# Two gated cross-attention layers, each followed by a mixture-of-experts feed-forward

A Trainium2 kernel in raw Bass, and a series of changes to it. Each change is traced through the code, then its result is given.

Each engine runs its own instruction stream, and explicit semaphore counts order every hand-over between engines. PE works through a list of 27 projection jobs into bank `j % 8`, and act or DVE takes each result. Act, DVE and Pool then split queries and keys into three bf16 parts, and DMAs lay these out in a ring of three `qcat`/`kcat` slots. A first pass over the scores finds row maxima, which return as extra rows of `qcat`; in the second pass act writes exponentials into 24 `p_slots`, Pool masks the diagonal blocks, PE multiplies by `v_aug` in groups of four heads, and act and DVE carry the results through `ot_sb` and `o_sb`. Projection, expert routing, the experts and the second layer follow under the same kind of waits.

## The inputs

The reference program's inputs, by name, type and shape:

~~~text
x: float32 [4, 256, 128]
ctx_512: float32 [4, 512, 64]
g_xattn: float32 [2]
g_ffn: float32 [2]
L0_xattn_Wk: float32 [128, 128]
L0_xattn_bk: float32 [128]
L0_xattn_Wq: float32 [128, 128]
L0_xattn_bq: float32 [128]
L0_xattn_Wv: float32 [128, 128]
L0_xattn_bv: float32 [128]
L0_xattn_Wck: float32 [64, 128]
L0_xattn_bck: float32 [128]
L0_xattn_Wcq: float32 [128, 128]
L0_xattn_bcq: float32 [128]
L0_xattn_Wcv: float32 [64, 128]
L0_xattn_bcv: float32 [128]
L0_xattn_Wp: float32 [128, 128]
L0_xattn_bp: float32 [128]
L0_ffn_gate_w: float32 [8, 128]
L0_ffn_wi_gate: float32 [8, 512, 128]
L0_ffn_wi_up: float32 [8, 512, 128]
L0_ffn_wo: float32 [8, 128, 512]
L1_xattn_Wq: float32 [128, 128]
L1_xattn_bq: float32 [128]
L1_xattn_Wk: float32 [64, 128]
L1_xattn_bk: float32 [128]
L1_xattn_Wv: float32 [64, 128]
L1_xattn_bv: float32 [128]
L1_ffn_Wg: float32 [8, 128]
L1_ffn_bg: float32 [8]
L1_ffn_w1: float32 [8, 256, 128]
L1_ffn_w2: float32 [8, 128, 128]
~~~

## The kernel

This version passes the check below. Parts that the changes do not touch are left out, as marked.

~~~python
from contextlib import ExitStack
import concourse.bass as bass
from concourse import mybir
F32 = mybir.dt.float32
BF16 = mybir.dt.bfloat16
U32 = mybir.dt.uint32
ALU = mybir.AluOpType
ACT = mybir.ActivationFunctionType
AX = mybir.AxisListType
P = 128
BANK = 512
EPS = 1e-5
CAPACITY_FACTOR = 1.25
NEG = -1.0e30
Q_PART = (0, 0, 0, 1, 1, 2)
K_PART = (0, 1, 2, 0, 1, 0)
B_Q, B_CQ, B_K = range(3)
def flamingo_gated_kernel(nc, a, out):
    B, S, D = a["x"].shape
    SC, DC = a["ctx_512"].shape[1:]
    H = 16
    HD = D // H
    SCALE = float(HD) ** -0.5
    NT = B * S // P
    QT = S // P
    NC = B * SC // P
    CT = SC // P
    TOK = B * S
    E = a["L0_ffn_gate_w"].shape[0]
    NF0 = a["L0_ffn_wi_gate"].shape[1] // P
    NF1 = a["L1_ffn_w1"].shape[1] // 2 // P
    CAPACITY = max(int(TOK / E * CAPACITY_FACTOR), 1)
    assert D == P and QT == 2 and CT == 4 and NF1 == 1 and NF0 == 4 and E == 8 and HD == 8
    PAIR, PAR = H // 2, 2
    ROWS = HD * len(Q_PART)
    ROWS_M = ROWS + 3
    QW = 2 * S
    KW = S + SC
    XW = QW + KW
    HA = HD + 1
    QUAD = 4
    NPT = 2 * 3 * QUAD
    RING = 3
    ctx = ExitStack()
    with ctx:
        def sb(name, shape, dt=F32):
            return ctx.enter_context(nc.sbuf_tensor(name, shape, dt))
        def sem(name):
            return ctx.enter_context(nc.semaphore(name))
# ... lines 50 to 85 left out
        h_t = sb("h_t", [P, TOK])
        c_t = sb("c_t", [DC + 1, NC * P])
        qk = sb("qk", [P, 2, XW])
        qk_r = sb("qk_r", [P, 2, XW])
        parts = sb("parts", [P, B, 3, XW], BF16)
        qcat = sb("qcat", [P, RING, PAR, PAIR, QW], BF16)
        kcat = sb("kcat", [P, RING, PAIR, KW], BF16)
        v_aug = sb("v_aug", [P, NT + NC, H, HA])
        N_P_PARTS = RING * 3 * XW // (2 * BANK)
        N_P_MORE = NPT - 2 * (2 * XW // BANK) - N_P_PARTS
        p_more = sb("p_more", [P, N_P_MORE * BANK])
        p_slots = [x.rearrange("p (s n) -> p s n", n=BANK)[:, i, :]
                   for x, m in ((qk[:, :, :].rearrange("p s n -> p (s n)"), 2 * XW // BANK),
                                (qk_r[:, :, :].rearrange("p s n -> p (s n)"), 2 * XW // BANK),
                                (parts[:, 0:RING].rearrange("p b c n -> p (b c n)")[:, 0:N_P_PARTS * 2 * BANK]
                                 .bitcast(F32), N_P_PARTS),
                                (p_more[:, :], N_P_MORE)) for i in range(m)]
# ... lines 103 to 106 left out
        nmax_t = sb("nmax_t", [2 * PAR * 3 * PAIR // 2, 2, S], BF16)
        o_sb = sb("o_sb", [P, 2, 2 * QT, QUAD, HA])
        o_rec = sb("o_rec", [P, 2, 2 * QT, QUAD])
        o_n = sb("o_n", [P, 2, 2 * QT, QUAD, HD])
        y_sb, y_t = h_sb, h_t
        x1_sb = sb("x1_sb", [P, NT, D])
        c_sb = x1_sb[:, :, :].rearrange("p t (u d) -> p (t u) d", d=DC)
        lg = sb("lg", [P, NT, E])
        top = sb("top", [P, NT, 8])
# ... lines 116 to 125 left out
        NRAW = 2
        def q_place(slot, first, n):
            return qcat[:, slot].rearrange("p a b n -> p (a b n)").bitcast(F32)[:, first:first + n]
        def k_place(slot, first, n):
            return kcat[:, slot].rearrange("p b n -> p (b n)").bitcast(F32)[:, first:first + n]
# ... lines 131 to 143 left out
        psum = ctx.enter_context(nc.psum_tensor("psum", [P, 8 * BANK], F32))
        def bank(i, n=1):
            return psum[:, i * BANK:(i + n) * BANK]
        in_x = sem("in_x")
        in_ctx = sem("in_ctx")
        in_w = sem("in_w")
        in_late = sem("in_late")
        consts = sem("consts")
        zero_in = [sem(f"zero_in{n}") for n in range(RING)]
        ones_in = [sem(f"ones_in{n}") for n in range(RING)]
        perm_in = sem("perm_in")
        tanh_in = sem("tanh_in")
        stats_in = [sem(f"stats_in{i}") for i in range(4)]
        rstd_in = [sem(f"rstd_in{i}") for i in range(4)]
        h_in = [sem(f"h_in{i}") for i in range(4)]
        job_done = sem("job_done")
        job_act = sem("job_act")
        job_dve = sem("job_dve")
        high_in = sem("high_in")
        rest_in = sem("rest_in")
        mid_in = sem("mid_in")
        parts_in = sem("parts_in")
        cat_in = [sem(f"cat_in{n}") for n in range(B)]
        cat_pool = sem("cat_pool")
        s1_full = sem("s1_full")
        s1_free = sem("s1_free")
        split_in = sem("split_in")
        mrow_in = [sem(f"mrow_in{n}") for n in range(2 * B)]
        s2_full = sem("s2_full")
        p_in = sem("p_in")
        masked = sem("masked")
        pv_done = sem("pv_done")
        ot_in = sem("ot_in")
        o_full = sem("o_full")
        o_clear = sem("o_clear")
# ... lines 179 to 215 left out
        p1t_full = sem("p1t_full")
        p1t_in = sem("p1t_in")
        o1_full = sem("o1_full")
        stored = sem("stored")
        dve_step = sem("dve_step")
        act_step = sem("act_step")
        pool_step = sem("pool_step")
        def linker(eng, s):
            count = [0]
            def link(ins):
                count[0] += 1
                ins.then_inc(s, 1)
                eng.wait_ge(s, count[0])
            return link
        jobs = [("ct", i, "act") for i in range(NC // 4)] + [("bias", 0, "act")]
        for b in range(B):
            jobs += [("xt", b // 2, "dve")] * (b % 2 == 0)
            jobs += [("q", b, "act"), ("k", b, "act"), ("ck", b, "act"), ("v", b, "act"), ("cv", b, "act")]
        def job_at(kind, index):
            return [j for j, (k, i, _) in enumerate(jobs) if (k, i) == (kind, index)][0]
        def taken_count(j):
            return sum(e == jobs[j][2] for _, _, e in jobs[:j + 1])
        def wait_taken(eng, j):
            eng.wait_ge(job_dve if jobs[j][2] == "dve" else job_act, taken_count(j))
        NPART = 2 * B
        PP = PAIR // 2
        def units_of(part):
            first = PP * (part % 2)
            u = [("cross", part, t, pair) for t in range(QT) for pair in range(first, first + PP)]
            u += [("late", part, 1, g) for g in range(first // 2, (first + PP) // 2)]
            return u + [("early", part, 0, first // 4)]
        TURN_LAG = 3
        N1 = len(units_of(0))
        pass1 = []
# ... lines 250 to 255 left out
        turn_at = {u[1]: i for i, u in enumerate(pass1) if u[0] == "turn"}
        split_after = {b: max(i for i, u in enumerate(pass1) if u[0] != "turn" and u[1] == b)
                       for b in range(NPART)}
        LEAD = N1 + 9
        def pass1_before(head):
            return min(len(pass1), LEAD + -(-head * (N1 + 1) // (H // 2)))
        NHEAD = B * H
        def q_cols(kind):
            return kind * S
        def k_cols(kind):
            return kind * S
        NHT = TOK // BANK
        TPH = BANK // P
        def expert_weights(layer, e):
            if layer == 0:
                return [a["L0_ffn_wi_gate"][e].rearrange("(n f) d -> f n d", f=P),
                        a["L0_ffn_wi_up"][e].rearrange("(n f) d -> f n d", f=P),
                        a["L0_ffn_wo"][e].rearrange("d (n f) -> d n f", f=P)]
            return [a["L1_ffn_w1"][e, 0:P, :].unsqueeze(1), a["L1_ffn_w1"][e, P:2 * P, :].unsqueeze(1),
                    a["L1_ffn_w2"][e].unsqueeze(1)]
        def nf_of(layer):
            return NF0 if layer == 0 else NF1
        def tr_jobs(layer):
            if layer == 0:
                return [[(m, n) for n in range(NF0)] for m in range(3)]
            return [[(m, 0) for m in range(3)]]
        block = ctx.enter_context(nc.Block())
        def experts_of(layer):
            nf = nf_of(layer)
            units = [(e, s, f) for e in range(E) for s in range(NHT) for f in range(nf)]
            lag = 2 if layer == 0 else 1
            down_after = {}
            trans_after = {}
            per = NHT * nf
            nj = len(tr_jobs(layer))
            for n in range(E * NHT):
                down_after.setdefault(min((n + 1) * nf - 1 + lag, len(units) - 1), []).append(n)
            for e in range(1, E):
                for j in range(nj):
                    at = (e - 1) * per + (3 + j if layer == 0 else 1)
                    trans_after.setdefault(at, []).append((e, j))
            return units, down_after, trans_after, nj
        O_BANK, OT_BANK = 6, 7
        TAKE_AT = 1
        N_CONSTS = 8
        COUNT_AFTER = 1
        KV1_BANK = [2, 3, 4, 5, 6, 7, 2, 3]
        N_IN_LATE = 11
        N_IN_W = 14
        ORDER = [experts_of(layer) for layer in range(2)]
        def lay_out(eng, b, groups, laid):
            for par, r in groups:
                half = slice(64 * par, 64 * par + 64)
                rows = slice(64 * par + HD * r, 64 * par + HD * (r + 1))
                eng.dma_start(qcat[rows, b % RING, par], parts[half, b, Q_PART[r], 0:QW]).then_inc(laid, 16)
                eng.dma_start(kcat[rows, b % RING], parts[half, b, K_PART[r], QW:XW]).then_inc(laid, 16)
            if b >= RING:
                for par in range(PAR):
                    other = slice(64 * (1 - par), 64 * (1 - par) + 3)
                    eng.dma_start(qcat[64 * par + ROWS:64 * par + ROWS_M, b % RING, par],
                                  qcat[other, b % RING, par]).then_inc(laid, 16)
        GROUPS = [(par, r) for par in range(PAR) for r in range(len(Q_PART))]
        SPLIT_DVE = 2
        N_POOL = 4
        def wait_laid(eng, b):
            if b == 0:
                eng.wait_ge(cat_pool, 32 * N_POOL)
            eng.wait_ge(cat_in[b], 32 * (len(GROUPS) - (N_POOL if b == 0 else 0)) + (16 * PAR if b >= RING else 0))
        @block.sync
        def _(sp):
            sp.dma_start(x_sb[:, :, :], a["x"].rearrange("b (t p) d -> p (b t) d", p=P)).then_inc(in_x, 16)
            sp.dma_start(c_sb[:, :, :], a["ctx_512"].rearrange("b (t p) d -> p (b t) d", p=P)).then_inc(in_ctx, 16)
            for b in range(RING):
                sp.wait_ge(parts_in, b + 1)
                sp.wait_ge(zero_in[b], 2)
                lay_out(sp, b, GROUPS[:len(GROUPS) - N_POOL] if b == 0 else GROUPS, cat_in[b])
            count = [0]
            def load(dst, src):
                sp.dma_start(dst, src).then_inc(in_late, 16)
                count[0] += 1
            load(w_p[:, :], a["L0_xattn_Wp"])
            load(b_p[:, :], a["L0_xattn_bp"].partition_broadcast(P))
            load(gw_rows[:, 0, :], a["L0_ffn_gate_w"])
            load(gw_rows[:, 1, :], a["L1_ffn_Wg"])
            load(b_g[:, :], a["L1_ffn_bg"].partition_broadcast(P))
            load(w1_q[:, :], a["L1_xattn_Wq"])
            load(b1_row[:, :], a["L1_xattn_bq"].unsqueeze(0))
            for w, n in ((w1_k, "k"), (w1_v, "v")):
                load(w[0:DC, :], a["L1_xattn_W" + n])
                load(w[DC:DC + 1, :], a["L1_xattn_b" + n].unsqueeze(0))
            assert count[0] == N_IN_LATE, count[0]
            for n in range(NPART):
                sp.wait_ge(s1_free, turn_at[n] + 1)
                for kind in range(2):
                    for par in range(PAR):
                        r = 3 * PP * (PAR * kind + par)
                        dst = qcat[64 * par + ROWS:64 * par + ROWS_M, n // 2 % RING, par]
                        sp.dma_start(dst[:, PP * (n % 2):PP * (n % 2 + 1), kind * S:kind * S + S],
                                     nmax_t[r:r + 3 * PP, n % 2, :]).then_inc(mrow_in[n], 16)
                if n == 2:
                    sp.wait_ge(s2_full, 3 * H)
                    sp.wait_ge(parts_in, B)
                    lay_out(sp, B - 1, GROUPS, cat_in[B - 1])
                if n == 4:
                    sp.wait_ge(s2_full, 3 * H * 2)
                    for e in range(NRAW):
                        for m, w in enumerate(expert_weights(0, e)):
                            sp.dma_start(raw[:, e, m, :, :], w).then_inc(raw_in[0][e], 16)
            for layer in range(2):
                nj = len(tr_jobs(layer))
                for e in range(NRAW if layer == 0 else 0, E):
                    if layer == 1 and e < NRAW:
                        sp.wait_ge(tr_full[0], len(tr_jobs(0)) * (E - NRAW + e + 1))
                    else:
                        sp.wait_ge(tr_full[layer], nj * (e - NRAW + 1))
                    for m, w in enumerate(expert_weights(layer, e)):
                        sp.dma_start(raw[:, e % NRAW, m, 0:nf_of(layer), :], w).then_inc(raw_in[layer][e % NRAW], 16)
            out_v = out.rearrange("b (t p) d -> p (b t) d", p=P)
            for s in range(NHT):
                sp.wait_ge(x4_in, s + 1)
                sp.dma_start(out_v[:, s * TPH:(s + 1) * TPH, :], x_sb[:, s * TPH:(s + 1) * TPH, :]).then_inc(stored, 16)
            sp.wait_ge(stored, 16 * NHT)
        @block.gpsimd
        def _(pool):
            link = linker(pool, pool_step)
            made = [0]
            def const(ins):
                made[0] += 1
                ins.then_inc(consts, 1)
                pool.wait_ge(consts, made[0])
# ... lines 386 to 389 left out
            const(pool.memset(half_neg[:, :], -0.5))
            const(pool.memset(c_t[DC:DC + 1, :], 1.0))
            const(pool.tensor_copy(ident_b[:, :], ident[:, :]))
            def lay_ones(slot):
                pool.wait_ge(zero_in[slot], 2)
                for par in range(PAR):
                    r = 64 * par + ROWS
                    pool.dma_start(kcat[r:r + 3, slot], ones_b[0:3 * PAIR, :]).then_inc(ones_in[slot], 16)
            pool.memset(kcat[:, 0], 0.0).then_inc(zero_in[0], 1)
            lay_ones(0)
            def rstd(i):
                pool.wait_ge(stats_in[i], NT)
                link(pool.tensor_scalar(ln_rstd[:, :], ln_mv[:, :, 1], EPS, None, ALU.add))
                pool.tensor_tensor(ln_rstd[:, :], ln_rstd[:, :], half_neg[:, :], ALU.pow).then_inc(rstd_in[i], 1)
            rstd(0)
            link(pool.memset(mask_b[:, :], 0.0))
            const(pool.affine_select(out=mask_b[:, :], in_=mask_b[:, :], pattern=[[-1, P]], compare_op=ALU.is_ge,
                                     fill=NEG, base=0, channel_multiplier=1))
            const(pool.affine_select(out=upto_b[:, :], in_=ones_b[:, 0:P], pattern=[[1, P]], compare_op=ALU.is_ge,
                                     fill=0.0, base=0, channel_multiplier=-1))
            const(pool.iota(iota_e[:, :], pattern=[[1, E]], base=0, channel_multiplier=0,
                            allow_small_or_imprecise_dtypes=True))
            const(pool.memset(v_aug[:, :, :, HD:HA], 1.0))
            pool.wait_ge(parts_in, 1)
            lay_out(pool, 0, GROUPS[len(GROUPS) - N_POOL:], cat_pool)
            pool.memset(qcat[:, 2], 0.0).then_inc(zero_in[2], 1)
            pool.memset(kcat[:, 2], 0.0).then_inc(zero_in[2], 1)
            for slot in range(1, RING):
                lay_ones(slot)
            for b in range(SPLIT_DVE, B):
                pool.wait_ge(high_in, b + 1)
                pool.wait_ge(rest_in, b)
                pool.wait_ge(parts_in, SPLIT_DVE)
                pool.tensor_tensor(qk_r[:, b % 2, :], qk[:, b % 2, :], parts[:, b, 0, :],
                                   ALU.subtract).then_inc(rest_in, 1)
            for b in range(SPLIT_DVE, B):
                pool.wait_ge(mid_in, b - SPLIT_DVE + 1)
                pool.tensor_tensor(parts[:, b, 2, :], qk_r[:, b % 2, :], parts[:, b, 1, :],
                                   ALU.subtract).then_inc(parts_in, 1)
            pool.wait_ge(in_late, 16 * N_IN_LATE)
            pool.wait_ge(tanh_in, 1)
            link(pool.tensor_scalar(bp_g[:, :], b_p[:, :], tanh_g[:, 0:1], None, ALU.mult))
            pool.tensor_tensor(x1_sb[:, :, :], x_sb[:, :, :], bp_g[:, :].unsqueeze(1).to_broadcast([P, NT, D]),
                               ALU.add).then_inc(xb_in, 1)
            def normalise(n):
                pool.wait_ge(rec_in, n + 1)
                link(pool.tensor_tensor(o_n[:, n % 2].rearrange("p k h d -> p (k h) d"),
                                        o_sb[:, n % 2].rearrange("p k h d -> p (k h) d")[:, :, 0:HD],
                                        o_rec[:, n % 2].rearrange("p k h -> p (k h)").unsqueeze(2)
                                        .to_broadcast([P, 2 * QT * QUAD, HD]), ALU.mult))
                b, at = n // (H // QUAD), n % (H // QUAD) * QUAD * HD
                pool.tensor_tensor(y_sb[:, QT * b:QT * (b + 1), at:at + QUAD * HD],
                                   o_n[:, n % 2, 0:QT].rearrange("p t h d -> p t (h d)"),
                                   o_n[:, n % 2, QT:2 * QT].rearrange("p t h d -> p t (h d)"),
                                   ALU.add).then_inc(y_in, 1)
            for head in range(NHEAD):
                pool.wait_ge(p_in, 3 * head + 1)
                diag = p_slots[(3 * head) % NPT].rearrange("p (c q) -> p c q", q=P)[:, 0:3:2, :]
                pool.affine_select(out=diag, in_=diag, pattern=[[0, 2], [1, P]], compare_op=ALU.is_ge, fill=0.0,
                                   base=0, channel_multiplier=-1).then_inc(masked, 1)
                if head % QUAD == QUAD - 1 and head >= 3 * QUAD:
                    normalise(head // QUAD - 3)
            normalise(NHEAD // QUAD - 3)
            normalise(NHEAD // QUAD - 2)
            normalise(NHEAD // QUAD - 1)
            for i in range(1, 4):
                rstd(i)
        @block.scalar
        def _(act):
            link = linker(act, act_step)
            count = [0]
            def load(dst, src):
                act.dma_start(dst, src).then_inc(in_w, 16)
                count[0] += 1
            load(w_ck[0:DC, :], a["L0_xattn_Wck"])
            load(w_ck[DC:DC + 1, :], a["L0_xattn_bck"].unsqueeze(0))
            load(w_cv[0:DC, :], a["L0_xattn_Wcv"])
            load(w_cv[DC:DC + 1, :], a["L0_xattn_bcv"].unsqueeze(0))
            load(w_q[:, :], a["L0_xattn_Wq"])
            load(w_cq[:, :], a["L0_xattn_Wcq"])
            load(w_k[:, :], a["L0_xattn_Wk"])
            for c, name in ((B_Q, "bq"), (B_CQ, "bcq"), (B_K, "bk")):
                load(b_rows[c:c + 1, :], a["L0_xattn_" + name].unsqueeze(0))
            load(w_v[:, :], a["L0_xattn_Wv"])
            load(b_v[DC:DC + 1, :], a["L0_xattn_bv"].unsqueeze(0))
            load(gates[:, 0:2], a["g_xattn"].partition_broadcast(P))
            load(gates[:, 2:4], a["g_ffn"].partition_broadcast(P))
            assert count[0] == N_IN_W, count[0]
            act.wait_ge(in_w, 16 * N_IN_W)
            act.activation(tanh_g[:, :], gates[:, :], ACT.Tanh).then_inc(tanh_in, 1)
            for j, (kind, i, engine) in enumerate(jobs):
                if engine != "act":
                    continue
                act.wait_ge(job_done, j + 1)
                if kind in ("q", "k", "ck") and i >= 2:
                    act.wait_ge(rest_in, i - 1)
                src, dst = bank(j % 8), qk[:, i % 2, :]
                if kind == "ct":
                    act.activation(c_t[0:DC, i * BANK:(i + 1) * BANK], src[0:DC, :], ACT.Copy).then_inc(job_act, 1)
                elif kind == "bias":
                    act.activation(b_col[:, :], src[:, 0:3], ACT.Copy).then_inc(job_act, 1)
                elif kind == "q":
                    act.wait_ge(job_act, taken_count(job_at("bias", 0)))
                    act.activation(dst[:, 0:S], src[:, 0:S], ACT.Identity, bias=b_col[:, B_Q:B_Q + 1])
                    act.activation(dst[:, S:QW], src[:, S:QW], ACT.Identity,
                                   bias=b_col[:, B_CQ:B_CQ + 1]).then_inc(job_act, 1)
                elif kind == "k":
                    act.activation(dst[:, QW:QW + S], src[:, 0:S], ACT.Identity,
                                   bias=b_col[:, B_K:B_K + 1]).then_inc(job_act, 1)
                elif kind == "v":
                    act.activation(v_aug[:, QT * i:QT * (i + 1), :, 0:HD],
                                   src[:, 0:QT * D].rearrange("p (t h d) -> p t h d", t=QT, h=H),
                                   ACT.Copy).then_inc(job_act, 1)
                elif kind == "cv":
                    act.activation(v_aug[:, NT + CT * i:NT + CT * (i + 1), :, 0:HD],
                                   src.rearrange("p (t h d) -> p t h d", t=CT, h=H), ACT.Copy).then_inc(job_act, 1)
                else:
                    act.activation(dst[:, QW + S:XW], src[:, :], ACT.Copy).then_inc(job_act, 1)
                    if i >= SPLIT_DVE:
                        act.wait_ge(job_act, taken_count(j))
                        act.activation(parts[:, i, 0, :], dst, ACT.Copy).then_inc(high_in, 1)
            for b in range(SPLIT_DVE, B):
                act.wait_ge(rest_in, b + 1)
                act.activation(parts[:, b, 1, :], qk_r[:, b % 2, :], ACT.Copy).then_inc(mid_in, 1)
            def take_values(n):
                act.wait_ge(pv_done, n + 1)
                if n >= 1:
                    act.wait_ge(o_full, n)
                act.activation(ot_sb[:, :], bank(O_BANK), ACT.Copy).then_inc(ot_in, 1)
            act.wait_ge(parts_in, B)
            for u in range(3 * NHEAD):
                head, w = u // 3, (S + P if u % 3 == 0 else BANK)
                if u == 2 * (2 * XW // BANK):
                    for n in range(RING):
                        wait_laid(act, n)
                act.wait_ge(s2_full, u + 1)
                if u >= NPT and u % (3 * QUAD) == 0:
                    act.wait_ge(pv_done, u // (3 * QUAD) - 1)
                act.activation(p_slots[u % NPT][:, 0:w], bank(4 + u % 2)[:, 0:w], ACT.Exp,
                               scale=SCALE).then_inc(p_in, 1)
                if u % (3 * QUAD) == TAKE_AT and u > 2 * 3 * QUAD:
                    take_values(u // (3 * QUAD) - 2)
            take_values(NHEAD // QUAD - 2)
            take_values(NHEAD // QUAD - 1)
            act.wait_ge(yt_full, 1)
            act.activation(y_t[:, 0:BANK], bank(0), ACT.Copy).then_inc(yt_act, 1)
            def take_ht(i):
                act.wait_ge(ht_full[i], 1)
                act.activation(h_t[:, 0:BANK], bank(0), ACT.Copy).then_inc(ht_act[i], 1)
            def experts(layer):
                units, _, trans_after, nj = ORDER[layer]
                take_ht(1 + 2 * layer)
                act.wait_ge(gap_in[layer], 1)
                act.activation(e_gap[:, :], gap[:, :], ACT.Exp).then_inc(e_gap_in[layer], 1)
                def take_weights(e, j):
                    k = nj * e + j
# ... lines 546 to 549 left out
                    if layer == 0:
                        dst = w_t[:, e % 2, w[0][0], :]
                        act.activation(dst, bank(k % 2), ACT.Copy).then_inc(wt_in[layer], 1)
                    else:
                        dst = w_t[:, e % 2, :, 0:P]
                        src = bank(k % 2)[:, 0:3 * P].rearrange("p (m f) -> p m f", m=3)
                        act.activation(dst, src, ACT.Copy).then_inc(wt_in[layer], 1)
                for j in range(nj):
                    take_weights(0, j)
# ... lines 559 to 566 left out
            for j in range(2 * B):
                act.wait_ge(kv1_full, j + 1)
                src = bank(KV1_BANK[j])
                if j < B:
                    act.activation(k1_t[:, j * BANK:(j + 1) * BANK], src, ACT.Copy).then_inc(kv1_act, 1)
                else:
                    dst = v1[:, CT * (j - B):CT * (j - B + 1), :]
                    act.activation(dst, src.rearrange("p (t d) -> p t d", t=CT), ACT.Copy).then_inc(kv1_act, 1)
            take_ht(2)
            for s in range(NHT):
# ... lines 577 to 587 left out
        def _(dve):
            link = linker(dve, dve_step)
            def permute_weights():
                dve.wait_ge(in_w, 16 * N_IN_W)
                for dst, src in ((w_perm[:, 0, :], w_q), (w_perm[:, 1, :], w_cq), (w_perm[:, 2, :], w_k),
                                 (w_perm[0:DC + 1, 3, :], w_ck), (b_perm[:, :], b_rows)):
                    dve.tensor_copy(dst.rearrange("k (par d pair) -> k par d pair", pair=PAIR, par=PAR),
                                    src[:, :].rearrange("k (pair par d) -> k par d pair", pair=PAIR, par=PAR))\
                       .then_inc(perm_in, 1)
# ... lines 597 to 610 left out
            def zero(slot):
                dve.memset(qcat[:, slot], 0.0).then_inc(zero_in[slot], 1)
                if slot:
                    dve.memset(kcat[:, slot], 0.0).then_inc(zero_in[slot], 1)
            zero(0)
            norm(0, x_sb, in_x, {0: 16})
            for j, (kind, i, engine) in enumerate(jobs):
                if kind == "xt":
                    dve.wait_ge(job_done, j + 1)
                    dve.tensor_copy(h_t[:, i * BANK:(i + 1) * BANK], bank(j % 8)).then_inc(job_dve, 1)
                elif kind == "cv" and i < SPLIT_DVE:
                    dve.wait_ge(job_act, taken_count(job_at("ck", i)))
                    dve.tensor_copy(parts[:, i, 0, :], qk[:, i, :]).then_inc(high_in, 1)
                    dve.wait_ge(high_in, i + 1)
                    dve.tensor_tensor(qk_r[:, i, :], qk[:, i, :], parts[:, i, 0, :],
                                      ALU.subtract).then_inc(rest_in, 1)
# ... lines 627 to 631 left out
            def split_max(n):
                dve.wait_ge(s1_free, split_after[n] + 1)
                whole = nmax[:, n % 2].rearrange("p t k (r q) -> p t (k r) q", q=PP)
                part = [nmax_p[:, n % 2, :, :, i, :] for i in range(3)]
                link(dve.tensor_copy(part[0], whole))
                link(dve.tensor_tensor(nmax_r[:, :, :, :], whole, part[0], ALU.subtract))
                link(dve.tensor_copy(part[1], nmax_r[:, :, :, :]))
                dve.tensor_tensor(part[2], nmax_r[:, :, :, :], part[1], ALU.subtract).then_inc(split_in, 1)
            def take_sums(n):
                dve.wait_ge(o_full, n + 1)
                if n >= 2:
                    dve.wait_ge(y_in, n - 1)
                dve.tensor_copy(o_sb[:, n % 2], bank(OT_BANK).rearrange("p (k h c) -> p k h c", k=2 * QT, h=QUAD)
                                [:, :, :, 0:HA]).then_inc(o_taken, 1)
                dve.wait_ge(o_taken, n + 1)
                dve.reciprocal(o_rec[:, n % 2].rearrange("p k h -> p (k h)"),
                               o_sb[:, n % 2].rearrange("p k h d -> p (k h) d")[:, :, HD]).then_inc(rec_in, 1)
            dve.wait_ge(job_done, len(jobs))
            for j in range(len(jobs) - 8, len(jobs)):
                wait_taken(dve, j)
# ... lines 652 to 687 left out
            def take_ht(i):
                dve.wait_ge(ht_full[i], 2)
                dve.tensor_copy(h_t[:, BANK:TOK], bank(1)).then_inc(ht_dve[i], 1)
# ... lines 691 to 719 left out
            def combine(layer):
                if layer == 0:
                    dve.wait_ge(count_full, 1)
                    flat = "p k t e -> p (k t e)"
                    link(dve.tensor_scalar(fits[:, :, :, :].rearrange(flat), bank(7)[:, 0:2 * NT * E],
                                           float(CAPACITY) + 0.5, None, ALU.is_le))
                    link(dve.tensor_tensor(pick[:, :, :, :].rearrange(flat), pick[:, :, :, :].rearrange(flat),
                                           fits[:, :, :, :].rearrange(flat), ALU.mult))
                link(dve.tensor_tensor(comb[:, :, :], pick[:, 0, :, :], pick[:, 1, :, :], ALU.add))
# ... lines 729 to 769 left out
            def max1(t):
                dve.wait_ge(sc1_full, t + 1)
                dve.tensor_reduce(s1_nmax[:, t:t + 1], bank(t % 2), AX.X, ALU.max, negate=True).then_inc(nm1_in, 1)
# ... lines 773 to 789 left out
        def _(pe):
            pe.wait_ge(consts, 4)
            for j, (kind, i, engine) in enumerate(jobs):
# ... lines 793 to 807 left out
                elif kind == "q":
                    if i % 2 == 0:
                        wait_taken(pe, job_at("xt", i // 2))
                    for c in range(2):
                        ins = pe.matmul(dst[:, c * S:(c + 1) * S], w_perm[:, c, :],
# ... lines 813 to 834 left out
                ins.then_inc(job_done, 1)
            for j in range(len(jobs) - 8, len(jobs)):
                wait_taken(pe, j)
            def masked_scores(dst, q, k, width):
                pe.matmul(dst, q, k, start=True, stop=False, skip_group_check=True)
                return pe.matmul(dst[:, width - P:width], ident_b[:, :], mask_b[:, :], start=False, stop=True,
                                 skip_group_check=True)
            def pass1_unit(i):
# ... lines 843 to 855 left out
                b = part // 2
                if kind == "cross" and t == 0 and g == 0:
                    wait_laid(pe, b)
                    if b < RING:
                        pe.wait_ge(ones_in[b], 16 * PAR)
                for par in range(PAR):
                    q, k = qcat[:, b % RING, par], kcat[:, b % RING]
                    dst = bank(first + par)
                    if kind == "cross":
# ... lines 865 to 875 left out
            def scores2(head, part):
                b, h = head // H, head % H
                u = 3 * head + part
                if u >= 2:
                    pe.wait_ge(p_in, u - 1)
                if head % (H // 2) == 0 and part == 0:
                    pe.wait_ge(mrow_in[head // (H // 2)], 16 * 2 * PAR)
                dst, q, k = bank(4 + u % 2), qcat[:, b % RING, h % 2, h // 2, :], kcat[:, b % RING, h // 2, :]
                if part == 0:
                    pe.matmul(dst[:, 0:S], k[:, 0:P], q[:, 0:S], start=True, stop=True)
                    ins = pe.matmul(dst[:, S:S + P], k[:, P:S], q[:, P:S], start=True, stop=True)
                else:
                    for c in range(2):
                        key = S + (2 * (part - 1) + c) * P
                        ins = pe.matmul(dst[:, c * S:(c + 1) * S], k[:, key:key + P], q[:, S:QW],
                                        start=True, stop=True)
                ins.then_inc(s2_full, 1)
            def values(n, r):
                if r == 0:
                    if n >= 1:
                        pe.wait_ge(ot_in, n)
                    pe.wait_ge(masked, QUAD * (n + 1))
                if r == 2:
                    pe.wait_ge(p_in, 3 * QUAD * (n + 1))
                for j in range(QUAD):
                    head = QUAD * n + j
                    b, h = head // H, head % H
                    if r < 2:
                        p = p_slots[(3 * head) % NPT][:, (0 if r == 0 else S):(S if r == 0 else S + P)]
                        cols, v = slice(r * P, S), QT * b + r
                    else:
                        c = r - 2
                        p = p_slots[(3 * head + 1 + c // 2) % NPT][:, (c % 2) * S:(c % 2 + 1) * S]
                        cols, v = slice(S, 2 * S), NT + CT * b + c
                    ins = pe.matmul(bank(O_BANK)[32 * j:32 * j + HA, cols], v_aug[:, v, h, :], p,
                                    start=r in (0, 2), stop=r in (1, ROUNDS - 1), skip_group_check=True)
                if r == ROUNDS - 1:
                    ins.then_inc(pv_done, 1)
            def turn_values(n):
                pe.wait_ge(ot_in, n + 1)
                if n >= 1:
                    pe.wait_ge(o_taken, n)
                for k in range(2 * QT):
                    ins = pe.transpose(bank(OT_BANK)[:, k * P:(k + 1) * P], ot_sb[:, k * P:(k + 1) * P], ident[:, :])
                ins.then_inc(o_full, 1)
            ROUNDS = 2 + CT
            NG = NHEAD // QUAD
            pe.wait_ge(consts, N_CONSTS)
            pe.wait_ge(o_clear, 1)
            done = 0
            for u in range(3 * QUAD * (NG + 1)):
                n, k = u // (3 * QUAD), u % (3 * QUAD)
                if u % 3 == 0:
                    while done < pass1_before(u // 3):
                        pass1_unit(done)
                        done += 1
                if n < NG:
                    scores2(u // 3, u % 3)
                if n >= 2 and k == 3:
                    turn_values(n - 2)
                if n >= 1 and k % 2 == 1:
                    values(n - 1, k // 2)
            turn_values(NG - 1)
            pe.wait_ge(in_late, 16 * N_IN_LATE)
            pe.wait_ge(p_in, 3 * NHEAD)
            for layer in range(2):
                pe.transpose(bank(4)[:, layer * E:(layer + 1) * E], gw_rows[:, layer, :], ident[0:E, 0:E])
            pe.transpose(bank(4)[:, 2 * E:2 * E + 1], b1_row[:, :], ident[0:1, 0:1]).then_inc(gw_full, 1)
            pe.wait_ge(s1_free, len(pass1))
            for s in range(NHT):
                for t in range(TPH):
                    pe.wait_ge(y_in, H // QUAD * ((s * TPH + t) // QT + 1))
                    ins = pe.transpose(bank(s)[:, t * P:(t + 1) * P], y_sb[:, s * TPH + t, :], ident[:, :])
                ins.then_inc(yt_full, 1)
            for s in range(NHT):
                pe.wait_ge([yt_act, yt_dve][s], 1)
                for t in range(TPH):
                    tok = (s * TPH + t) * P
                    ins = pe.matmul(bank(2 + s)[:, t * P:(t + 1) * P], y_t[:, tok:tok + P], w_p[:, :],
                                    start=True, stop=True)
                ins.then_inc(proj_full, 1)
            def transpose_h(i):
                for s in range(NHT):
                    for t in range(TPH):
                        pe.wait_ge(h_in[i], s * TPH + t + 1)
                        ins = pe.transpose(bank(s)[:, t * P:(t + 1) * P], h_sb[:, s * TPH + t, :], ident[:, :])
                    ins.then_inc(ht_full[i], 1)
                pe.wait_ge(ht_act[i], 1)
                pe.wait_ge(ht_dve[i], 1)
            def experts(layer):
# ... lines 966 to 973 left out
                def transpose_weights(e, j):
                    k = nj * e + j
                    if j == 0:
                        pe.wait_ge(raw_in[layer][e % NRAW], 48 * (e // NRAW + 1))
                    if k >= 2:
                        pe.wait_ge(wt_in[layer], k - 1)
                    for c, (m, f) in enumerate(tr_jobs(layer)[j]):
                        ins = pe.transpose(bank(k % 2)[:, c * P:(c + 1) * P], raw[:, e % NRAW, m, f, :], ident[:, :])
                    ins.then_inc(tr_full[layer], 1)
                def go_down(n):
                    e, s = n // NHT, n % NHT
                    pe.wait_ge(wt_in[layer], nj * (e + 1))
                    pe.wait_ge(hh_in[layer], nf * (n + 1))
                    if n >= 2:
                        pe.wait_ge(dn_taken[layer], n - 1)
                    for t in range(TPH):
                        for f in range(nf):
                            ins = pe.matmul(bank(6 + n % 2)[:, t * P:(t + 1) * P], hh[:, n % 2, f, t * P:(t + 1) * P],
                                            w_t[:, e % 2, 2, f * P:(f + 1) * P], start=(f == 0), stop=(f == nf - 1))
                    ins.then_inc(dn_full[layer], 1)
                for j in range(nj):
                    transpose_weights(0, j)
                for i, (e, s, f) in enumerate(units):
                    if s == 0 and f == 0:
                        pe.wait_ge(wt_in[layer], nj * e + (2 if layer == 0 else 1))
                    if i >= 2:
# ... lines 1000 to 1003 left out
                    ins.then_inc(gu_full[layer], 1)
                    if i == COUNT_AFTER and layer == 0:
                        pe.wait_ge(pick_in, 1)
                        dst = bank(7)[:, 0:2 * NT * E].rearrange("p (k t e) -> p k t e", k=2, t=NT)
# ... lines 1008 to 1039 left out
            def scores1(t):
                if t >= 2:
                    pe.wait_ge(p1_in, t - 1)
                b = t // QT
                pe.matmul(bank(t % 2), q1_t[:, t * P:(t + 1) * P], k1_t[:, b * SC:(b + 1) * SC],
                          start=True, stop=True).then_inc(sc1_full, 1)
# ... lines 1046 to 1063 left out
_INS = ['x', 'ctx_512', 'g_xattn', 'g_ffn', 'L0_xattn_Wk', 'L0_xattn_bk', 'L0_xattn_Wq', 'L0_xattn_bq', 'L0_xattn_Wv',
# ... lines 1065 to 1068 left out
def kernel(**inputs):
# ... lines 1070 to 1075 left out
    for name in _INS:
        arr = _np.ascontiguousarray(inputs[name])
        arrays[f"in_{name}_dram"] = arr
        aps[name] = nc.dram_tensor(f"in_{name}_dram", arr.shape, _mybir.dt.from_np(arr.dtype),
                                   kind="ExternalInput").ap()
    out = nc.dram_tensor("out_0_dram", inputs["x"].shape, _mybir.dt.float32, kind="ExternalOutput").ap()
# ... lines 1082 to 1085 left out
~~~

## The check

Each version is built for the chip and then run in the instruction-level simulator with its race detector on. The run must end, and the outputs must be finite and agree with the reference within bounds. A version can fail by a data race (a PSUM bank conflict among them), a semaphore race, a deadlock, NaN or inf, wrong values, a read of memory that it has not written, or a refusal by the build. The simulator fills memory that was never written with NaN and refuses most reads of bytes that still belong to an earlier tile.

## Change 1, to the kernel above

~~~diff
--- before.py
+++ after.py
@@ -160,6 +160,7 @@
         job_act = sem("job_act")
         job_dve = sem("job_dve")
         high_in = sem("high_in")
+        high_act = sem("high_act")
         rest_in = sem("rest_in")
         mid_in = sem("mid_in")
         parts_in = sem("parts_in")
@@ -296,7 +297,7 @@
                     trans_after.setdefault(at, []).append((e, j))
             return units, down_after, trans_after, nj
         O_BANK, OT_BANK = 6, 7
-        TAKE_AT = 1
+        TAKE_AT = 0
         N_CONSTS = 8
         COUNT_AFTER = 1
         KV1_BANK = [2, 3, 4, 5, 6, 7, 2, 3]
@@ -325,7 +326,7 @@
         def _(sp):
             sp.dma_start(x_sb[:, :, :], a["x"].rearrange("b (t p) d -> p (b t) d", p=P)).then_inc(in_x, 16)
             sp.dma_start(c_sb[:, :, :], a["ctx_512"].rearrange("b (t p) d -> p (b t) d", p=P)).then_inc(in_ctx, 16)
-            for b in range(RING):
+            def lay_out_first(b):
                 sp.wait_ge(parts_in, b + 1)
                 sp.wait_ge(zero_in[b], 2)
                 lay_out(sp, b, GROUPS[:len(GROUPS) - N_POOL] if b == 0 else GROUPS, cat_in[b])
@@ -333,17 +334,20 @@
             def load(dst, src):
                 sp.dma_start(dst, src).then_inc(in_late, 16)
                 count[0] += 1
-            load(w_p[:, :], a["L0_xattn_Wp"])
-            load(b_p[:, :], a["L0_xattn_bp"].partition_broadcast(P))
-            load(gw_rows[:, 0, :], a["L0_ffn_gate_w"])
-            load(gw_rows[:, 1, :], a["L1_ffn_Wg"])
-            load(b_g[:, :], a["L1_ffn_bg"].partition_broadcast(P))
-            load(w1_q[:, :], a["L1_xattn_Wq"])
-            load(b1_row[:, :], a["L1_xattn_bq"].unsqueeze(0))
-            for w, n in ((w1_k, "k"), (w1_v, "v")):
-                load(w[0:DC, :], a["L1_xattn_W" + n])
-                load(w[DC:DC + 1, :], a["L1_xattn_b" + n].unsqueeze(0))
-            assert count[0] == N_IN_LATE, count[0]
+            def load_late():
+                load(w_p[:, :], a["L0_xattn_Wp"])
+                load(b_p[:, :], a["L0_xattn_bp"].partition_broadcast(P))
+                load(gw_rows[:, 0, :], a["L0_ffn_gate_w"])
+                load(gw_rows[:, 1, :], a["L1_ffn_Wg"])
+                load(b_g[:, :], a["L1_ffn_bg"].partition_broadcast(P))
+                load(w1_q[:, :], a["L1_xattn_Wq"])
+                load(b1_row[:, :], a["L1_xattn_bq"].unsqueeze(0))
+                for w, n in ((w1_k, "k"), (w1_v, "v")):
+                    load(w[0:DC, :], a["L1_xattn_W" + n])
+                    load(w[DC:DC + 1, :], a["L1_xattn_b" + n].unsqueeze(0))
+                assert count[0] == N_IN_LATE, count[0]
+            lay_out_first(0)
+            lay_out_first(1)
             for n in range(NPART):
                 sp.wait_ge(s1_free, turn_at[n] + 1)
                 for kind in range(2):
@@ -352,6 +356,9 @@
                         dst = qcat[64 * par + ROWS:64 * par + ROWS_M, n // 2 % RING, par]
                         sp.dma_start(dst[:, PP * (n % 2):PP * (n % 2 + 1), kind * S:kind * S + S],
                                      nmax_t[r:r + 3 * PP, n % 2, :]).then_inc(mrow_in[n], 16)
+                if n == 0:
+                    lay_out_first(2)
+                    load_late()
                 if n == 2:
                     sp.wait_ge(s2_full, 3 * H)
                     sp.wait_ge(parts_in, B)
@@ -417,7 +424,7 @@
             for slot in range(1, RING):
                 lay_ones(slot)
             for b in range(SPLIT_DVE, B):
-                pool.wait_ge(high_in, b + 1)
+                pool.wait_ge(high_act, b - SPLIT_DVE + 1)
                 pool.wait_ge(rest_in, b)
                 pool.wait_ge(parts_in, SPLIT_DVE)
                 pool.tensor_tensor(qk_r[:, b % 2, :], qk[:, b % 2, :], parts[:, b, 0, :],
@@ -507,7 +514,7 @@
                     act.activation(dst[:, QW + S:XW], src[:, :], ACT.Copy).then_inc(job_act, 1)
                     if i >= SPLIT_DVE:
                         act.wait_ge(job_act, taken_count(j))
-                        act.activation(parts[:, i, 0, :], dst, ACT.Copy).then_inc(high_in, 1)
+                        act.activation(parts[:, i, 0, :], dst, ACT.Copy).then_inc(high_act, 1)
             for b in range(SPLIT_DVE, B):
                 act.wait_ge(rest_in, b + 1)
                 act.activation(parts[:, b, 1, :], qk_r[:, b % 2, :], ACT.Copy).then_inc(mid_in, 1)
@@ -527,7 +534,7 @@
                     act.wait_ge(pv_done, u // (3 * QUAD) - 1)
                 act.activation(p_slots[u % NPT][:, 0:w], bank(4 + u % 2)[:, 0:w], ACT.Exp,
                                scale=SCALE).then_inc(p_in, 1)
-                if u % (3 * QUAD) == TAKE_AT and u > 2 * 3 * QUAD:
+                if u % (3 * QUAD) == TAKE_AT and u >= 2 * 3 * QUAD:
                     take_values(u // (3 * QUAD) - 2)
             take_values(NHEAD // QUAD - 2)
             take_values(NHEAD // QUAD - 1)
@@ -919,6 +926,7 @@
                     ins = pe.transpose(bank(OT_BANK)[:, k * P:(k + 1) * P], ot_sb[:, k * P:(k + 1) * P], ident[:, :])
                 ins.then_inc(o_full, 1)
             ROUNDS = 2 + CT
+            ROUND_AT = (2, 4, 6, 8, 10, 11)
             NG = NHEAD // QUAD
             pe.wait_ge(consts, N_CONSTS)
             pe.wait_ge(o_clear, 1)
@@ -933,8 +941,8 @@
                     scores2(u // 3, u % 3)
                 if n >= 2 and k == 3:
                     turn_values(n - 2)
-                if n >= 1 and k % 2 == 1:
-                    values(n - 1, k // 2)
+                if n >= 1 and k in ROUND_AT:
+                    values(n - 1, ROUND_AT.index(k))
             turn_values(NG - 1)
             pe.wait_ge(in_late, 16 * N_IN_LATE)
             pe.wait_ge(p_in, 3 * NHEAD)
~~~

The change delays SP's slot 2 layout and late loads, gives act's copies their own semaphore high_act, sets TAKE_AT to 0 with an inclusive bound, and respaces the values rounds. Two things are to be checked: whether SP's s1_free wait before lay_out_first(2) and load_late depends on nothing they release, and whether every ot_in and pv_done wait is met by work issued ahead of it.

`pass1_before(0)` is `LEAD` = 11 + 9 = 20, so PE issues 20 pass-1 units ahead of the first `scores2`. Parts 0 and 1 hold 22 units, and `b = part // 2` makes all of them batch 0. With `TURN_LAG` 3, part 0's turn follows 14 units, so SP waits for 15. Those units need slot 0: 256 on `cat_in[0]` from `lay_out_first(0)`, 128 on `cat_pool`, and `ones_in[0]`. Pool gives the last two ahead of its `in_late` wait. Slot 2 and the late loads are not needed, so SP's wait is met. `high_act` gets two increments, and Pool awaits 1 and 2.

`take_values` runs at u = 24, 36, ..., 180 for groups 0 to 13, then for 14 and 15, which is 16 calls for 16 groups. The call for group n, up to 13, follows unit 12(n+2); its `pv_done` comes from round 5 at unit 12(n+2) - 1. For n = 1 to 14, round 0 of `values(n, 0)` stands at 12(n+1) + 2 and awaits the call behind unit 12(n+1); for n = 15 it awaits the first trailing call. For n up to 14, `turn_values(n)` stands at 12(n+2) + 3, and `turn_values(15)` follows the loop. Each wait is met by earlier work, and the trailing two calls need no more scores.

Verdict: it passes the check.

Result: the version passed the check.

## Change 2, on top of change 1

~~~diff
--- before.py
+++ after.py
@@ -229,9 +229,10 @@
                 eng.wait_ge(s, count[0])
             return link
         jobs = [("ct", i, "act") for i in range(NC // 4)] + [("bias", 0, "act")]
+        jobs += [("xt", 0, "dve")]
         for b in range(B):
-            jobs += [("xt", b // 2, "dve")] * (b % 2 == 0)
             jobs += [("q", b, "act"), ("k", b, "act"), ("ck", b, "act"), ("v", b, "act"), ("cv", b, "act")]
+            jobs += [("xt", 1, "dve")] * (b == 0)
         def job_at(kind, index):
             return [j for j, (k, i, _) in enumerate(jobs) if (k, i) == (kind, index)][0]
         def taken_count(j):
@@ -926,7 +927,6 @@
                     ins = pe.transpose(bank(OT_BANK)[:, k * P:(k + 1) * P], ot_sb[:, k * P:(k + 1) * P], ident[:, :])
                 ins.then_inc(o_full, 1)
             ROUNDS = 2 + CT
-            ROUND_AT = (2, 4, 6, 8, 10, 11)
             NG = NHEAD // QUAD
             pe.wait_ge(consts, N_CONSTS)
             pe.wait_ge(o_clear, 1)
@@ -941,8 +941,8 @@
                     scores2(u // 3, u % 3)
                 if n >= 2 and k == 3:
                     turn_values(n - 2)
-                if n >= 1 and k in ROUND_AT:
-                    values(n - 1, ROUND_AT.index(k))
+                if n >= 1 and k % 2 == 1:
+                    values(n - 1, k // 2)
             turn_values(NG - 1)
             pe.wait_ge(in_late, 16 * N_IN_LATE)
             pe.wait_ge(p_in, 3 * NHEAD)
~~~

The change moves job xt 1 to directly after batch 0's jobs and returns the values rounds to odd k. Two things are to be checked: whether DVE's high_in wait in the split of batch 1 can be met only by its own copy into parts, and whether the ot_in that values round 0 awaits at k = 1 comes from a take_values needing no later PE work.

In the version it starts from, DVE's copies for batches 0 and 1 are the two increments of `high_in`; act's copies increment `high_act`. A count of 2 therefore means both DVE copies are complete, however far act has run. With xt 1 at job 11, act may reach q 2 before batch 1 is split. It waits for `rest_in` 1 before it overwrites `qk[:, 0, :]`, and for 2 at q 3 before `qk[:, 1, :]`. Pool awaits `rest_in` 2 before its own first increment, so counts 1 and 2 are DVE's two subtracts. The place holds.

Round 0 of `values(n, 0)` now stands at unit 12(n+1) + 1 and awaits `ot_in` n. That comes from `take_values(n - 1)`, which act runs behind the exponential of unit 12(n+1), whose scores PE issued one unit earlier; for n = 15 it is the first trailing call, behind the last exponential. The call needs `pv_done` n, from round 5 at unit 12n + 11, and `o_full` n - 1, from `turn_values(n - 2)` at 12n + 3. For group 1 these are units 25, 24 and 23, with an `o_full` count of 0, so no wait is made. Everything awaited lies behind PE's position.

Verdict: it passes the check.

Result: the version passed the check.

## Change 3, to the kernel above

~~~diff
--- before.py
+++ after.py
@@ -228,9 +228,10 @@
                 eng.wait_ge(s, count[0])
             return link
         jobs = [("ct", i, "act") for i in range(NC // 4)] + [("bias", 0, "act")]
+        jobs += [("xt", 0, "dve")]
         for b in range(B):
-            jobs += [("xt", b // 2, "dve")] * (b % 2 == 0)
             jobs += [("q", b, "act"), ("k", b, "act"), ("ck", b, "act"), ("v", b, "act"), ("cv", b, "act")]
+            jobs += [("xt", 1, "dve")] * (b == 0)
         def job_at(kind, index):
             return [j for j, (k, i, _) in enumerate(jobs) if (k, i) == (kind, index)][0]
         def taken_count(j):
~~~

The change moves job xt 1 from just before batch 2's jobs to just after batch 0's. Two things are to be checked: whether high_in can reach the count DVE awaits in batch 1's split only once DVE's own copy into parts is complete, whatever act has reached, and whether every PSUM bank under the new job numbering is taken before PE refills it.

The list now puts xt 1 at job 11, cv 1 at 16 and ck 2 at 19. DVE walks it in order, so its second and last `job_dve` increment comes before the split of batch 1. In front of ck 2's copy into `parts`, act waits for `job_done`, its own `job_act`, and `rest_in` 1, which batch 0's subtract gives. What PE's jobs need from DVE, namely the result of `norm(0, ...)`, `w_perm`, `b_perm` and the `job_dve` counts, all precedes that split, so `job_done` brings no order after the split either.

That copy increments `high_in`, the semaphore on which DVE waits for 2. After batch 0 the count is 1. Act can raise it to 2 while DVE's copy into `parts[:, 1, 0, :]` is still running, and the subtract then reads it early. The Trainium skill, in "VectorE: DVE Perf Modes", says that the drain does not make a same-engine read-after-write safe, so this wait is the only guard. It is a semaphore race.

The banks do not decide it: readers use `bank(j % 8)` and `wait_taken` counts from the same list, so xt 1 moves from bank 0 to bank 3 with its count.

Verdict: it fails with a semaphore race.

Result: the version failed with a semaphore race.

~~~text
SemaphoreRace: Activation (I-609) increments semaphore 128:high_in from 2 to 3 and is not ordered after DVE (I-1514)'s wait for it >= 2, which can be met by DVE (I-1512) (incremented it to 2) and also by this update: on hardware the wait may pass after either.
~~~
